# A change to a kernel

A Trainium2 kernel in raw Bass for eight cores. Each change is traced through the code before it is run; then its result is given, and at the end why.

## The inputs

From the reference program:

~~~python
kernel_name = 'mk_macaron_d1_jaxref_r4_f9b17d'
~~~

The reference program's inputs, by name, type and shape, before any split over the cores:

~~~text
L0_attn_x: float32 [4, 512, 512]
L0_attn_Wq: float32 [2048, 512]
L0_attn_Wk: float32 [2048, 512]
L0_attn_Wv: float32 [2048, 512]
L0_attn_Wa: float32 [2048, 512]
L0_attn_ba: float32 [2048]
L0_attn_Wb: float32 [16, 512]
L0_attn_bb: float32 [16]
L0_attn_qconv_w: float32 [2048, 4]
L0_attn_qconv_b: float32 [2048]
L0_attn_kconv_w: float32 [2048, 4]
L0_attn_kconv_b: float32 [2048]
L0_attn_vconv_w: float32 [2048, 4]
L0_attn_vconv_b: float32 [2048]
L0_attn_Wg: float32 [2048, 512]
L0_attn_Wo: float32 [512, 2048]
L0_attn_ln_w: float32 [128]
L0_attn_ln_b: float32 [128]
L0_ffn_lut: float32 [16]
L0_ffn_gate_idx: int32 [1376, 512]
L0_ffn_up_idx: int32 [1376, 512]
L0_ffn_down_idx: int32 [512, 1376]
~~~

## The kernel

This version passes the check below. Parts that the changes do not touch are left out, as marked.

~~~python
from contextlib import ExitStack
import concourse.bass as bass
from concourse import mybir
F32 = mybir.dt.float32
F32R = mybir.dt.float32r
BF16 = mybir.dt.bfloat16
I32 = mybir.dt.int32
U8 = mybir.dt.uint8
U16 = mybir.dt.uint16
ALU = mybir.AluOpType
ACT = mybir.ActivationFunctionType
CORES = 8
P = 128
B, T, HID = 4, 512, 512
H, D, K = 16, 128, 4
N = H
INTER, LUT = 1376, 16
KH = HID // P
# ... lines 19 to 22 left out
TL = T * B // CORES
TO = TL // P
SUP, BLK = 32, 8
NB = SUP // BLK
NSUP = T // SUP
# ... lines 28 to 30 left out
GU_AT = [2 * KH * P * o for o in range(OT)]
GU = sum(2 * KH * rows(o) for o in range(OT))
WD = OT * HID
def mid(ap, axis, n):
# ... lines 35 to 37 left out
    return a.broadcast_to(shape)
def after(eng, sem, n):
    if n > 0:
        eng.wait_ge(sem, n)
class Space:
    def __init__(self, nc, ctx, tag):
        self.nc, self.ctx, self.tag = nc, ctx, tag
    def sb(self, name, shape, dt=F32):
        return self.ctx.enter_context(self.nc.sbuf_tensor(f"{self.tag}_{name}", shape, dt))
    def ps(self, name, n=1, shape=(P, 512), dt=F32):
        t = [self.ctx.enter_context(self.nc.psum_tensor(f"{self.tag}_{name}{j}", list(shape), dt)) for j in range(n)]
        return t if n > 1 else t[0]
    def sem(self, name):
        return self.ctx.enter_context(self.nc.semaphore(f"{self.tag}_{name}"))
    def sems(self, name, n):
        return [self.sem(f"{name}{j}") for j in range(n)]
# ... lines 54 to 58 left out
def row_stats(dve, x, n, st, mv, ve, stats):
# ... lines 60 to 65 left out
    dve.tensor_scalar(ve[:, :], mv[:, :, 1], EPS, None, ALU.add).then_inc(stats, 1)
def row_norm(dve, x, n, mv, rstd, xn, xn_done):
    for t in range(n):
        dve.tensor_scalar(xn[:, t, :], x[:, t, :], mv[:, t, 0:1], rstd[:, t:t + 1], ALU.subtract, ALU.mult)\
# ... lines 70 to 72 left out
SHIFTS = [shift for _, shift in DROP] + [-BASE * BYTE]
ACT_CAND = 3
def quantised_ffn(nc, xt, ident, x, lut, idx_d, gu_d, wd_d, W, w, w_in):
    with ExitStack() as ctx:
        s_ = Space(nc, ctx, "f1")
# ... lines 78 to 98 left out
        po01, po23, pgu, bits = (s_.ps(n, 1, (P, PIECE)) for n in ("po01", "po23", "pgu", "bits"))
# ... lines 100 to 102 left out
        idx_in = s_.sems("idx_in", 2)
# ... lines 104 to 114 left out
        stored = s_.sems("stored", 2)
# ... lines 116 to 148 left out
        def _(sp):
# ... lines 150 to 153 left out
            sp.dma_start(lut_sb[:, :], lut.rearrange("(o k) -> o k", o=1).broadcast_to([P, LUT])).then_inc(lut_in, 16)
# ... lines 155 to 157 left out
            for p in range(1, PIECES + 1):
# ... lines 159 to 164 left out
                if p == 1:
                    for h in range(2):
                        sp.dma_start(w[h][:, :, :, :], W[h]).then_inc(w_in[h], 16)
# ... lines 168 to 170 left out
        def _(pool):
# ... lines 172 to 179 left out
        def _(pe):
# ... lines 181 to 207 left out
        def _(act):
            def shifted(out, src, scale, by):
                b = SHIFTS.index(by)
                return act.activation(out, src, ACT.Identity, bias=shift[:, b:b + 1], scale=scale)
# ... lines 212 to 244 left out
            for p in range(PIECES):
# ... lines 246 to 251 left out
                if p == 0:
                    for k in range(KH):
                        act.wait_ge(tp_done, k + 1)
                        act.activation(xnT[:, k, :], po[k][:, :], ACT.Copy).then_inc(tp_free, 1)
# ... lines 256 to 259 left out
        def _(dve):
# ... lines 261 to 286 left out
            def hidden(o):
# ... lines 288 to 290 left out
                dve.tensor_tensor(hT[0:m, o, :], sil[0:m, :], pu[0:m, :], ALU.mult).then_inc(h_done, 1)
# ... lines 292 to 312 left out
            for t in range(TT):
                dve.wait_ge(o_done, TT * (WP - 1) + t + 1)
                dve.scalar_tensor_tensor(xt[:, t, :], po[t][:, :], 0.5, xt[:, t, :], ALU.mult, ALU.add).then_inc(y_done, 1)
MATS = "kvqag"
BACK = K // 2 * 2
def projections(nc, xt, ident, w, w_in, x1, live, k_d, v_d, a_d, q_d, g_d, b_d, W, cw_d, ba, Wb, bb):
    with ExitStack() as ctx:
        s_ = Space(nc, ctx, "pr")
# ... lines 321 to 342 left out
        pp = s_.ps("pp", RP)
        tp = s_.ps("tp", 2)
        par_in = s_.sem("par_in")
        out = s_.sems("out", 2)
# ... lines 347 to 353 left out
        UNITS = [(h, m) for h in range(H) for m in MATS]
        NCONV, NSIG = 3, 2
        def cols(m):
# ... lines 357 to 363 left out
        def conv_of(n):
            yt = y[conv_no(n) % RY]
            src = yt[:, BACK:BACK + TL] if UNITS[n][1] == "q" else yt[:, :]
            return src.rearrange("p (c t) -> p c t", t=SUP)
        block = ctx.enter_context(nc.Block())
        @block.sync
        def _(sp):
            sp.dma_start(wb[:, :, :], Wb.rearrange("(k p) h -> p k h", p=P)).then_inc(par_in, 16)
            sp.dma_start(bbc[:, :], bb.rearrange("(h o) -> h o", o=1)).then_inc(par_in, 16)
            sp.dma_start(liv[:, :], live.rearrange("(o t) -> o t", o=1).broadcast_to([H, T])).then_inc(par_in, 16)
# ... lines 374 to 380 left out
            for i in range(H // HC):
                hs = slice(i * HC, (i + 1) * HC)
# ... lines 383 to 394 left out
        def _(pool):
# ... lines 396 to 406 left out
        def _(pe):
# ... lines 408 to 420 left out
            for n, (h, m) in enumerate(UNITS):
# ... lines 422 to 428 left out
                lo, hi = cols(m)
                i = MATS.index(m)
                passes = [(p[h % 2][:, i, k, :], q[:, k, lo:hi]) for k in range(KH) for p, q in ((wl, xh), (wh, xl), (wh, xh))]
                for j, (p, q) in enumerate(passes):
                    last = pe.matmul(pp[n % RP][:, 0:hi - lo], p, q, start=(j == 0), stop=(j == len(passes) - 1))
                last.then_inc(proj_done, 1)
        @block.scalar
        def _(act):
            def load_w(h):
                after(act, wl_done, M * (h - 1))
                act.dma_start(w[h % 2][:, :, :, :], W[h]).then_inc(w_in[h % 2], 16)
            def split_w(n):
# ... lines 441 to 443 left out
                act.activation(wh[h % 2][:, i, :, :], w[h % 2][:, i, :, :], ACT.Copy).then_inc(wh_done, 1)
            for n in range(M):
                split_w(n)
            for k in range(KH):
                act.wait_ge(tp_done, k + 1)
                act.activation(xh[:, k, :], tp[k % 2][:, :], ACT.Copy).then_inc(xh_done, 1)
                act.activation(xnT[:, k, :], tp[k % 2][:, :], ACT.Copy).then_inc(tp_free, 1)
# ... lines 451 to 456 left out
            for n, (h, m) in enumerate(UNITS):
# ... lines 458 to 460 left out
                lo, hi = cols(m)
                p = pp[n % RP][:, 0:hi - lo]
                if m in "kvq":
                    i = MATS.index(m)
                    after(act, silu_done, conv_no(n) - RY + 1)
                    act.activation(y[conv_no(n) % RY][:, 0:hi - lo], p, ACT.Identity,
# ... lines 467 to 481 left out
        def _(dve):
# ... lines 483 to 491 left out
            dve.tensor_tensor(be[:, 0, :], be[:, 1, :], liv[:, :], ALU.mult).then_inc(b_done, 1)
            dve.wait_ge(b_done, 1)
            dve.tensor_scalar(be[:, 1, :], be[:, 0, :], -1.0 / D, None, ALU.mult).then_inc(b_done, 1)
            def silu(n):
                dve.wait_ge(gate_done, conv_no(n) + 1)
                r = res_of(*UNITS[n])
                dve.tensor_tensor(r, r, conv_of(n), ALU.mult).then_inc(silu_done, 1)
            for n, (h, m) in enumerate(UNITS):
# ... lines 500 to 503 left out
                i, lo, hi = MATS.index(m), *cols(m)
                wdt = hi - lo
# ... lines 506 to 508 left out
                for j in range(1, K):
                    if j > 1:
                        dve.wait_ge(taps, (K - 2) * c + j - 1)
                    ins = dve.scalar_tensor_tensor(yt[:, j:wdt], p[:, 0:wdt - j], cw[:, h, i, K - 1 - j:K - j], yt[:, j:wdt],
                                                   ALU.mult, ALU.add)
# ... lines 514 to 516 left out
def scan(nc, k_d, v_d, a_d, q_d, b_d, o, al_d):
    with ExitStack() as ctx:
        s_ = Space(nc, ctx, "sc")
        GR = 2
        HG = N // GR
        HEADS = [slice(g * HG, (g + 1) * HG) for g in range(GR)]
        TILE = P // SUP
        TG = HG // TILE
        CB = HG * BLK
        two = lambda name, shape: [s_.sb(f"{name}{u}", shape) for u in range(2)]
        k, v, a = (two(x, [P, N, SUP]) for x in "kva")
        b = two("b", [P, 2, N, SUP])
        kbq = two("kbq", [P, 2, N, SUP])
        r = two("r", [P, N, SUP])
        Dp = two("Dp", [P, NB, N, BLK + 1, BLK + 1])
        suf = two("suf", [P, NB + 1, N])
        KROW = [N * sum(BLK - 1 - i for i in range(s)) for s in range(BLK)]
        QROW = [N * sum(BLK - i for i in range(s)) for s in range(BLK + 1)]
        KP, QP = KROW[BLK - 1], QROW[BLK]
        kk = s_.sb("kk", [P, NB, KP])
        G = two("G", [P, NB, KP])
# ... lines 538 to 544 stand in the diff
        wS = two("wS", [CB, D])
        wF = two("wF", [P, TG, D])
        X = [s_.sb(f"X{g}", [CB, NB - 1, 2, HG * (SUP - BLK)]) for g in range(GR)]
        kx = s_.sb("kx", [P, NB, N, BLK])
        XF = [s_.sb(f"XF{g}", [P, TG, 2, TILE * SUP]) for g in range(GR)]
        kS = two("kS", [P, GR * TG, D])
        S = two("S", [P, HG, D])
        aT = s_.sb("aT", [N, D])
        Ab = s_.sb("Ab", [P, N, D])
        ident = s_.sb("ident", [P, P])
        ones = s_.sb("ones", [P, P])
        busy = s_.sb("busy", [P, 512], BF16)
        mask = s_.sb("mask", [CB, HG])
        mask_t = s_.sb("mask_t", [P, TILE])
        pG = s_.ps("pG")
        pZ = s_.ps("pZ", GR)
# ... lines 561 to 577 stand in the diff
        def is_q(c):
            return c >= QSUP
        def nq(c):
            return max(0, c - QSUP)
        def loads(c):
            return 16 * sum(5 if is_q(i) else 4 for i in range(c % 2, c + 1, 2))
        def blocks(ap):
            return ap.rearrange("p n (j t) -> p j n t", j=NB)
        CH = 2 * BLK
        CHAIN = NB * CH
        DP = BLK + NB
        XS = GR * (NB - 1)
        XALL = XS + GR
        ROWS = TILE
        WFS = 2
        LAST = NSUP - 1
        al_no = lambda c: GR + (2 * GR + 1) * c
        kt_no = lambda c, g: g if c == 0 else al_no(c - 1) + 1 + g
        wf_no = lambda c, g: al_no(c) + 1 + GR + g
        def x_no(c, p):
            return p if c == 0 else XS + XALL * (c - 1) + p + min(p // 2, GR)
# ... lines 599 to 601 left out
        def grams(c, p):
            qs = [("q", c, Q_AT[p])] if p in Q_AT and is_q(c) else []
            ks = [("k", c + 1, K_AT[p])] if p in K_AT and c < LAST else []
            return qs + ks
        GRAMS = [("k", 0, j) for j in range(NB)] + [m for c in range(NSUP) for p in range(XALL if c < LAST else XS) for m in grams(c, p)]
        G_NO = {m: i for i, m in enumerate(GRAMS)}
        def gram_bank(m):
            kind, c, i = m
            if kind == "k":
                return kk[:, i, :], G[c % 2][:, i, :], pG[:, 0:KP]
            if i == 0:
                return kq[:, :, 0:QROW[1]], Gq[c % 2][:, :, 0:QROW[1]], pG[:, :].rearrange("p (j x) -> p j x", j=NB)
            return kq[:, i - 1, QROW[1]:], Gq[c % 2][:, i - 1, QROW[1]:], pG[:, 0:QP - QROW[1]]
        def pc(g, c, j):
# ... lines 616 to 621 stand in the diff
            return pZ[g][:, :].rearrange("p (i n t) -> p i n t", i=2, t=SUP)
        FILL_START, FILL_CROSS = 8, 3
        FILLS, FILLQ = (4, 4, 4, 4, 4, 4, 8, 12), (2, 1, 0, 0, 0, 0, 4, 7)
        UPDATES = ({7: ((0, 0), (0, 1)), 0: ((0, 2), (0, 3)), 1: ((1, 0), (1, 1)), 2: ((1, 2), (1, 3))},
                   {7: [(0, i) for i in range(TILE)], 1: [(1, i) for i in range(TILE)]})
        def updates(c, p):
            of = c if p >= XS else c - 1
            return [(of, i, r_) for i, r_ in UPDATES[is_q(of)].get(p, ()) if 0 <= of < LAST - 1]
        def keys(eng, c):
            u = c % 2
            eng.wait_ge(in_done[u], loads(c))
            if c >= 2:
                eng.wait_ge(x_mm, x_no(c - 2, XS - 1) + 1)
                if c >= 3:
                    eng.wait_ge(x_mm, xf_no(c - 3, GR - 1) + 1)
                for g in range(GR):
                    after(eng, z_mm[g], c - 2)
            eng.tensor_tensor(kbq[u][:, 0, :, :], k[u][:, :, :], b[u][:, 1, :, :], ALU.mult).then_inc(kb_done, 1)
# ... lines 640 to 642 left out
            kv, kbv = blocks(k[u][:, :, :]), blocks(kbq[u][:, 0, :, :])
            for s in range(BLK - 1):
                m = BLK - 1 - s
                ins = eng.tensor_tensor(kk[:, :, KROW[s]:KROW[s + 1]].rearrange("p j (n t) -> p j n t", n=N),
                                         kbv[:, :, :, s + 1:], kv[:, :, :, s:s + 1].broadcast_to([P, NB, N, m]), ALU.mult)
            ins.then_inc(kk_done, 1)
        @block.sync
        def _(sp):
            def load(c):
                u = c % 2
                if c >= 2:
# ... lines 654 to 657 left out
                    sp.wait_ge(x_mm, xf_no(c - 2, GR - 1) + 1)
                    sp.wait_ge(t_mm, kt_no(c - 2, GR - 1) + 1)
                    if is_q(c - 2):
                        sp.wait_ge(kq_done, nq(c - 1))
                        for g in range(GR):
                            sp.wait_ge(z_mm[g], c - 1)
                for dst, src in ((k, k_d), (a, a_d), (v, v_d)):
                    sp.dma_start(dst[u][:, :, :], src[:, c]).then_inc(in_done[u], 16)
                sp.dma_start(b[u][:, :, :, :], b_d[c:c + 1].broadcast_to([P, 2, N, SUP])).then_inc(in_done[u], 16)
                if is_q(c):
                    sp.dma_start(kbq[u][:, 1, :, :], q_d[:, c - QSUP]).then_inc(in_done[u], 16)
            load(0)
            for c in range(NSUP):
                if c < LAST:
                    load(c + 1)
                    sp.wait_ge(t_out, al_no(c) + 1)
                    sp.dma_start(al_d[c], aT[:, :]).then_inc(al_st, 16)
                    sp.wait_ge(al_st, 16 * (c + 1))
                    for g in range(GR):
                        after(sp, s_dec[g], c)
                    sp.dma_start(Ab[:, :, :], al_d[c:c + 1].broadcast_to([P, N, D])).then_inc(al_ld, 16)
        @block.gpsimd
        def _(pool):
            identity_step(pool, ident, consts)
            pool.memset(ones[:, :], 1.0).then_inc(consts, 1)
            pool.memset(mask[:, :], 1.0).then_inc(consts, 1)
            pool.wait_ge(consts, 4)
            pool.affine_select(out=mask[:, :], in_=mask[:, :], compare_op=ALU.is_ge, fill=0.0, base=0,
                               pattern=[[-BLK, HG]], channel_multiplier=1).then_inc(consts, 1)
            pool.wait_ge(consts, 5)
            pool.affine_select(out=mask[:, :], in_=mask[:, :], compare_op=ALU.is_ge, fill=0.0, base=BLK - 1,
                               pattern=[[BLK, HG]], channel_multiplier=-1).then_inc(consts, 1)
# ... lines 690 to 692 left out
                               pattern=[[-SUP, TILE]], channel_multiplier=1).then_inc(consts, 1)
            pool.wait_ge(consts, 8)
            pool.affine_select(out=mask_t[:, :], in_=mask_t[:, :], compare_op=ALU.is_ge, fill=0.0, base=SUP - 1,
                               pattern=[[SUP, TILE]], channel_multiplier=-1).then_inc(consts, 1)
            pool.wait_ge(consts, CONSTS)
            pool.wait_ge(cleared, CLEARED)
            def decays(c):
                u = c % 2
                if c >= 2:
                    for g in range(GR):
# ... lines 703 to 709 stand in the diff
                for s in range(BLK, 0, -1):
                    av = blocks(a[u][:, :, :])[:, :, :, s - 1:s]
                    after(pool, dp_step, n if s < BLK else 0)
                    pool.tensor_tensor(Dp[u][:, :, :, s - 1, s:], Dp[u][:, :, :, s, s:],
                                       av.broadcast_to([P, NB, N, BLK + 1 - s]), ALU.mult).then_inc(dp_step, 1)
                    n += 1
                pool.tensor_tensor(r[u][:, :, :], v[u][:, :, :], b[u][:, 0, :, :], ALU.mult).then_inc(r_done, 1)
                for j in range(NB - 1, -1, -1):
                    pool.wait_ge(dp_step, n)
                    pool.tensor_tensor(suf[u][:, j, :], suf[u][:, j + 1, :], Dp[u][:, j, :, 0, BLK], ALU.mult).then_inc(dp_step, 1)
                    n += 1
            def queries(c):
                u = c % 2
                if nq(c):
                    pool.wait_ge(G_mm, G_NO["q", c - 1, NB] + 1)
                for s in range(BLK):
                    m = BLK - s
                    ins = pool.tensor_tensor(kq[:, :, QROW[s]:QROW[s + 1]].rearrange("p j (n t) -> p j n t", n=N),
                                             blocks(kbq[u][:, 1, :, :])[:, :, :, s:],
                                             blocks(k[u][:, :, :])[:, :, :, s:s + 1].broadcast_to([P, NB, N, m]), ALU.mult)
                ins.then_inc(kq_done, 1)
            def q_pairs(c):
                u = c % 2
                pool.wait_ge(G_out, G_NO["q", c, NB] + 1)
                for s in range(BLK):
                    f = Gq[u][:, :, QROW[s]:QROW[s + 1]].rearrange("p j (n t) -> p j n t", n=N)
                    pool.tensor_tensor(f, f, Dp[u][:, :, :, s + 1, s + 1:], ALU.mult).then_inc(dq_done, 1)
            def o_mult(c):
                u = c % 2
# ... lines 739 to 745 stand in the diff
                        ins = pool.tensor_tensor(f, f, e.broadcast_to([P, hi - lo, N, BLK - s]), ALU.mult)
                        if hi == NB:
                            ins.then_inc(om_done, 1)
            def state_decay(c, g):
                pool.wait_ge(al_ld, 16 * (c + 1))
                pool.wait_ge(z_mm[g], c + 1)
                after(pool, s_sum[g], ROWS * c)
                pool.tensor_tensor(S[g][:, :, :], S[g][:, :, :], Ab[:, HEADS[g], :], ALU.mult).then_inc(s_dec[g], 1)
            decays(0)
            pool.wait_ge(kk_done, 1)
            keys(pool, 1)
            for c in range(NSUP):
                if c and is_q(c - 1):
                    q_pairs(c - 1)
                    o_mult(c - 1)
                if c < LAST:
                    decays(c + 1)
                if c < LAST - 1:
                    state_decay(c, 0)
                if c < LAST and is_q(c + 1):
# ... lines 766 to 768 left out
                if c < LAST - 1:
                    state_decay(c, 1)
            q_pairs(LAST)
            o_mult(LAST)
        @block.tensor
        def _(pe):
            def gram(m):
                kind, c, i = m
                if i == 0:
                    pe.wait_ge(kk_done if kind == "k" else kq_done, c + 1 if kind == "k" else nq(c) + 1)
                src, _, bank = gram_bank(m)
                after(pe, G_out, G_NO[m])
                pe.matmul(bank, ones[:, :], src, start=True, stop=True).then_inc(G_mm, 1)
            def turn(no, srcs):
                after(pe, t_out, no)
                for i, src in enumerate(srcs):
                    rows_ = src.shape[1]
                    last = pe.transpose(pT[0:rows_, i * D:(i + 1) * D], src, ident[:, :])
                last.then_inc(t_mm, 1)
            def tiles(t, first):
                return [t[:, first + TILE * i:first + TILE * (i + 1), :].rearrange("p n t -> p (n t)") for i in range(TG)]
            def k_tiles(c, g):
                pe.wait_ge(in_done[c % 2], loads(c))
                turn(kt_no(c, g), tiles(k[c % 2], g * HG))
# ... lines 793 to 795 left out
            def cross(c, j, g):
# ... lines 797 to 801 left out
                after(pe, x_out, x_no(c, GR * j + g))
                for i in range(1 + is_q(c)):
                    last = pe.matmul(pX[0:CB, i * HG * rem:(i + 1) * HG * rem], kx[:, j, HEADS[g], :].rearrange("p n t -> p (n t)"),
                                     kbq[u][:, i, HEADS[g], (j + 1) * BLK:], start=True, stop=True)
                last.then_inc(x_mm, 1)
            def cross_super(c, g):
                Q = 1 + is_q(c + 1)
                after(pe, x_out, xf_no(c, g))
                for t in range(TG):
                    hs = slice(g * HG + t * TILE, g * HG + (t + 1) * TILE)
                    for i in range(Q):
                        at = (t * Q + i) * P
                        last = pe.matmul(pX[:, at:at + P], k[c % 2][:, hs, :].rearrange("p n t -> p (n t)"),
                                         kbq[(c + 1) % 2][:, i, hs, :], start=True, stop=True)
                last.then_inc(x_mm, 1)
            def z_start(c, g):
                u = c % 2
                pe.wait_ge(kb_done, c + 1)
                pe.wait_ge(in_done[u], loads(c))
                after(pe, s_sum[1], ROWS * (c - 2) + ROWS)
                if c >= 2:
                    pe.wait_ge(zf[g], NB * (c - 1))
                for n in range(HG):
                    last = pe.matmul(zbank(g)[:, 0:1 + is_q(c), n, :], S[g][:, n, :],
                                     kbq[u][:, 0:1 + is_q(c), g * HG + n, :], start=True, stop=True)
                last.then_inc(z_mm[g], 1)
# ... lines 828 to 834 stand in the diff
                w = (1 + is_q(c)) * HG * (SUP - (j + 1) * BLK)
                pe.matmul(pC[g][:, 0:w], wS[g][:, :], X[g][:, j, :, :].rearrange("p i x -> p (i x)")[:, 0:w],
                          start=True, stop=True).then_inc(c_mm[g], 1)
            def correct_super(c, g):
# ... lines 839 to 845 stand in the diff
                    last = pe.matmul(pc(g, c, NB - 1)[:, :, t * TILE:(t + 1) * TILE, :], wF[g][:, t, :], XF[g][:, t, 0:Q, :],
                                     start=True, stop=True)
                last.then_inc(c_mm[g], 1)
            def update(c, g, i):
                if g == 0 and i < 2:
                    pe.wait_ge(zf[i], NB * (c + 1))
                elif i < 2:
                    pe.wait_ge(s_sum[0], ROWS * c + i + 3)
                else:
                    pe.wait_ge(s_sum[g], ROWS * c + i - 1)
                at = slice(SUP * i, SUP * (i + 1))
                pe.wait_ge(s_dec[g], c + 1)
                pe.matmul(u_bank(i), ident[:, :], S[g][:, i::TILE, :], start=True, stop=False)
                for t in range(TG):
                    last = pe.matmul(u_bank(i)[:, t * D:(t + 1) * D], kS[c % 2][at, g * TG + t, :], wF[g][at, t, :],
# ... lines 861 to 868 stand in the diff
            for g in range(GR):
                k_tiles(0, g)
            for m in GRAMS[0:NB]:
                gram(m)
            for p in range(XS):
                cross(0, p // GR, p % GR)
                stay_busy(FILL_CROSS)
            for c in range(NSUP):
                more = c < LAST
                for p in range(XALL if more else XS):
                    j, g = p // GR, p % GR
# ... lines 880 to 886 left out
                    if j < NB - 1 and more:
# ... lines 888 to 890 left out
                    if p == 0 and more:
# ... lines 892 to 894 left out
                    if more and p in (3, 5):
                        z_start(c + 1, p // 4)
                    if more and p in (4, 5):
                        k_tiles(c + 1, p - 4)
                    if more and p in (1, 3):
                        cross_super(c, p // 2)
                    stay_busy((FILLQ if is_q(c) else FILLS)[p])
        @block.scalar
        def _(act):
            def copy_G(m):
                kind, c, i = m
                _, dst, src = gram_bank(m)
                act.wait_ge(G_mm, G_NO[m] + 1)
                for g in range(GR):
                    if kind == "k":
                        after(act, chain[g], CHAIN * (c - 1))
                if kind == "q":
                    after(act, o_step, BLK * (nq(c) - 1))
                act.activation(dst, src, ACT.Copy).then_inc(G_out, 1)
            def turn(no, dst, n=TG, lanes=P):
                act.wait_ge(t_mm, no + 1)
                act.activation(dst, pT[0:lanes, 0:n * D], ACT.Copy).then_inc(t_out, 1)
            def copy_k(c, g):
                after(act, u_mm[g], ROWS * (c - 1))
                turn(kt_no(c, g), kS[c % 2][:, g * TG:(g + 1) * TG, :].rearrange("p t d -> p (t d)"))
# ... lines 920 to 922 left out
            def order_k(c):
# ... lines 924 to 926 left out
                act.activation(kx[:, :, :, :], blocks(k[c % 2][:, :, :]), ACT.Copy).then_inc(kx_done, 1)
            def masked(dst, src, mask_, ins_of):
                for n in range(mask_.shape[1]):
                    ins = act.activation(dst[..., n, :], src[..., n, :], ACT.Copy, scale=mask_[:, n:n + 1])
                ins.then_inc(ins_of, 1)
            def x_mask(c, j, g):
                Q, rem = 1 + is_q(c), SUP - (j + 1) * BLK
                w = Q * HG * rem
                act.wait_ge(x_mm, x_no(c, GR * j + g) + 1)
# ... lines 936 to 941 stand in the diff
                after(act, c_mm[g], NB * c)
                masked(XF[g][:, :, 0:Q, :].rearrange("p t i (n s) -> p t i n s", n=TILE),
                       pX[:, 0:TG * Q * P].rearrange("p (t i n s) -> p t i n s", t=TG, i=Q, n=TILE), mask_t, x_out)
            def copy_state(c, g, i):
                act.wait_ge(u_mm[g], ROWS * c + i + 1)
                act.activation(S[g][:, i::TILE, :], u_bank(i).rearrange("p (t d) -> p t d", d=D), ACT.Copy).then_inc(s_sum[g], 1)
            act.wait_ge(consts, CONSTS)
            act.wait_ge(cleared, CLEARED)
            order_k(0)
            for g in range(GR):
# ... lines 952 to 954 left out
            for p in range(XS):
                x_mask(0, p // GR, p % GR)
            for c in range(NSUP):
                more = c < LAST
                if more:
                    order_k(c + 1)
                for p in range(XALL if more else XS):
                    j, g = p // GR, p % GR
                    if j < NB - 1:
                        act.wait_ge(w_mm[g], (NB - 1) * c + j + 1)
                        after(act, c_mm[g], NB * c + j)
                        act.activation(wS[g][:, :], pC[g][0:CB, 0:D], ACT.Copy).then_inc(w_out[g], 1)
# ... lines 967 to 972 stand in the diff
                        x_mask(c + 1, j, g)
                    for m in grams(c, p)[1:]:
                        copy_G(m)
                    if p == 0 and more:
                        copy_decays(c)
                    for u in updates(c, p):
                        copy_state(*u)
                    if more and p in (4, 5):
                        copy_k(c + 1, p - 4)
                    if more and p in (1, 3):
                        xf_mask(c, p // 2)
        @block.vector
        def _(dve):
            def k_pairs(c, s):
                u, m = c % 2, BLK - 1 - s
                if s == 0:
                    dve.wait_ge(dp_step, DP * (c + 1))
                    dve.wait_ge(G_out, G_NO["k", c, NB - 1] + 1)
                f = G[u][:, :, KROW[s]:KROW[s + 1]].rearrange("p j (n t) -> p j n t", n=N)
                dve.tensor_tensor(f, f, Dp[u][:, :, :, s + 1, s + 1:BLK], ALU.mult).then_inc(dg_done, 1)
            def at(c, j):
# ... lines 994 to 1075 stand in the diff
                dve.memset(suf[u][:, :, :], 1.0).then_inc(cleared, 1)
                dve.memset(S[u][:, :, :], 0.0).then_inc(cleared, 1)
            dve.wait_ge(cleared, CLEARED)
            keys(dve, 0)
            for s in range(BLK - 1):
                k_pairs(0, s)
            LEAD = 4
            def spare(c):
                w = {}
# ... lines 1085 to 1095 stand in the diff
                    put(c > 0 and is_q(c - 1), (1 + i // 4, "second", 1 + i % 4), o_add, c - 1, i)
                return w
            for c in range(NSUP):
                more = c < LAST
                work = spare(c)
                def between(*key):
                    for fn, args in work.get(key, ()):
                        fn(*args)
                for j in range(NB):
                    begin(c, 0, j)
                    for s in range(LEAD):
                        mult(c, 0, j, s)
                        between(j, "first", 2 * s)
                        add(c, 0, j, s)
                        between(j, "first", 2 * s + 1)
                    if j < NB - 1:
                        carry(c, 0, j)
                    begin(c, 1, j)
                    between(j, "both", 0)
                    for s in range(LEAD, BLK - 1):
                        mult(c, 0, j, s)
                        mult(c, 1, j, s - LEAD)
                        add(c, 0, j, s)
                        add(c, 1, j, s - LEAD)
                    mult(c, 1, j, LEAD - 1)
                    if j < NB - 1 or more:
                        finish(c, 0, j)
                    add(c, 1, j, LEAD - 1)
                    if j < NB - 1:
                        carry(c, 1, j)
                    for s in range(LEAD, BLK - 1):
                        mult(c, 1, j, s)
                        between(j, "second", 2 * (s - LEAD))
                        add(c, 1, j, s)
                        between(j, "second", 2 * (s - LEAD) + 1)
                    if j < NB - 1 or more:
                        finish(c, 1, j)
                    between(j, "second", 6)
            for s in range(BLK):
                o_add(LAST, s)
def out_ffn(nc, o, g_d, x1, out, Wo, lnw_d, lnb_d, gu_d, wd_d):
    with ExitStack() as ctx:
        s_ = Space(nc, ctx, "ou")
        C = TL // SUP
        wo = s_.sb("wo", [P, H, HID])
        gu = s_.sb("gu", [P, GU])
        wd = s_.sb("wd", [P, OT, HID])
        g = s_.sb("g", [P, C, N, SUP])
        og = s_.sb("og", [P, N, TL])
        R = 2
        sq = [s_.sb(f"sq{j}", [P, N, SUP]) for j in range(R)]
        COLS = N * SUP // P
# ... lines 1148 to 1163 left out
        busy = s_.sb("busy", [P, 512], BF16)
        FILL0, FILL1, FILL2 = 4, 1, 14
        pm = s_.ps("pm", 2)
        pv = s_.ps("pv", 2)
        pr = s_.ps("pr")
        po = s_.ps("po", 2)
        pt = s_.ps("pt")
# ... lines 1171 to 1182 left out
        def _(sp):
# ... lines 1184 to 1195 left out
        def _(pool):
            identity_step(pool, ident, consts_done)
            pool.memset(half[:, :], -0.5).then_inc(consts_done, 1)
            pool.memset(avg[:, :], 1.0 / D).then_inc(consts_done, 1)
            pool.memset(busy[:, :], 1.0).then_inc(consts_done, 1)
            pool.wait_ge(consts_done, 5)
            for i in range(2):
                pool.wait_ge(e_done, i + 1)
                h = slice(i * C // 2 * COLS, (i + 1) * C // 2 * COLS)
                pool.tensor_tensor(rs[:, h], ve[:, h], half[:, :].broadcast_to([P, C // 2 * COLS]), ALU.pow).then_inc(r_done, 1)
# ... lines 1206 to 1209 left out
        def _(pe):
            def stay_busy(n, bank):
                for _ in range(n):
                    pe.matmul(bank[:, :], busy[:, 0:P], busy[:, :], start=True, stop=True)
# ... lines 1214 to 1216 left out
            def var(c):
                pe.wait_ge(sq_done, c + 1)
                for i in range(COLS):
                    at = c * COLS + i
                    last = pe.matmul(pr[:, at:at + 1], flat(sq[c % R][:, :, :])[:, i * P:(i + 1) * P], avg[:, 0:1],
                                     start=True, stop=True)
                last.then_inc(v_done, 1)
            def spread(c):
                pe.wait_ge(r_done, 1 + c // (C // 2))
                after(pe, n_done, c - 1)
                for i in range(COLS):
                    at = c * COLS + i
                    last = pe.matmul(pv[c % 2][:, i * P:(i + 1) * P], rs[:, at:at + 1].broadcast_to([P, P]), ident[:, :],
# ... lines 1230 to 1258 left out
            for a in range(OT):
                m = rows(a)
                after(pe, h_done, a - 1)
                for mat, (bank, s) in enumerate(((pm, gate_done), (pv, up_done))):
                    for k in range(KH):
                        at = GU_AT[a] + (mat * KH + k) * m
                        last = pe.matmul(bank[a % 2][0:m, 0:TL], gu[:, at:at + m], xnT[:, k, :], start=(k == 0), stop=(k == KH - 1))
# ... lines 1266 to 1274 left out
        def _(act):
# ... lines 1276 to 1287 left out
            for k in range(KH):
                act.wait_ge(tp_done, k + 1)
                act.activation(xnT[:, k, :], (pt, pr)[k % 2][:, 0:TL], ACT.Copy).then_inc(tp_free, 1)
# ... lines 1291 to 1296 left out
        def _(dve):
# ... lines 1298 to 1301 left out
            def scale(c):
                dve.wait_ge(rb_done, c + 1)
                oc = flat(o[:, c, :, :])
                dve.tensor_tensor(oc, oc, pv[c % 2][:, :], ALU.mult).then_inc(n_done, 1)
            def gate(c):
                dve.wait_ge(a_done, c + 1)
                dve.tensor_tensor(og[:, :, c * SUP:(c + 1) * SUP], o[:, c, :, :], g[:, c, :, :], ALU.mult).then_inc(og_done, 1)
            for c in range(C):
                centre(c)
                if c % (C // 2) == C // 2 - 1:
                    dve.wait_ge(v_done, c + 1)
                    h = slice((c + 1 - C // 2) * COLS, (c + 1) * COLS)
                    dve.tensor_scalar(ve[:, h], pr[:, h], EPS * D, None, ALU.add).then_inc(e_done, 1)
# ... lines 1315 to 1321 left out
            for t in range(TO):
                dve.wait_ge(p_done, t + 1)
                dve.tensor_tensor(x[:, t, :], x[:, t, :], po[t][:, :], ALU.add).then_inc(x2_done, 1)
# ... lines 1325 to 1329 left out
                dve.tensor_scalar(va[:, t:t + 1], mv[:, t, 1:2], EPS, None, ALU.add).then_inc(stats, 1)
                dve.wait_ge(rstd_done, t + 1)
                dve.tensor_scalar(xn[:, t, :], x[:, t, :], mv[:, t, 0:1], rstd[:, t:t + 1], ALU.subtract, ALU.mult)\
                   .then_inc(xn_done, 1)
            for a in range(OT):
# ... lines 1335 to 1337 left out
                dve.tensor_tensor(hT[0:m, a, :], sil[a % 2][0:m, :], pv[a % 2][0:m, 0:TL], ALU.mult).then_inc(h_done, 1)
            for t in range(TO):
                dve.wait_ge(o_done, t + 1)
                dve.scalar_tensor_tensor(x[:, t, :], po[t][:, :], 0.5, x[:, t, :], ALU.mult, ALU.add).then_inc(y_done, 1)
def program(nc, t):
# ... lines 1343 to 1347 left out
    b_d, al_d = scratch("b_d", [NSUP, 2, N, SUP]), scratch("al_d", [NSUP, N, D])
    with ExitStack() as ctx:
        s_ = Space(nc, ctx, "ab")
        xt, ident = s_.sb("xt", [P, TT, HID]), s_.sb("ident", [P, P])
        w, w_in = [s_.sb(f"w{j}", [P, len(MATS), KH, P]) for j in range(2)], s_.sems("w_in", 2)
        quantised_ffn(nc, xt, ident, t["x"], t["lut"], t["idx"], gu_d, wd_d, t["W"], w, w_in)
        projections(nc, xt, ident, w, w_in, x1, t["live"], k_d, v_d, a_d, q_d, g_d, b_d, t["W"], t["conv"], t["ba"], t["Wb"], t["bb"])
# ... lines 1355 to 1357 left out
def kernel(**inputs):
# ... lines 1359 to 1361 left out
    g = {k.split("_", 2)[2]: np.asarray(v) for k, v in inputs.items()}
# ... lines 1363 to 1366 left out
    per_head = lambda W: W.reshape(H, D, KH, P).transpose(0, 3, 2, 1)
    conv = np.stack([np.concatenate([g[n + "conv_w"], g[n + "conv_b"][:, None]], axis=1).reshape(H, D, K + 1) for n in "kvq"], axis=2)
    shared = {
        "lut": g["lut"], "idx": np.concatenate(pieces, axis=1),
        "W": np.stack([per_head(g["W" + m]) for m in MATS], axis=2),
        "conv": conv.transpose(1, 0, 2, 3), "ba": g["ba"].reshape(H, D).T, "Wb": g["Wb"].T, "bb": g["bb"],
        "Wo": g["Wo"].T.reshape(H, D, HID).transpose(1, 0, 2), "ln_w": g["ln_w"], "ln_b": g["ln_b"],
# ... lines 1374 to 1388 left out
~~~

## The check

Each version is built for the chip and then run in the instruction-level simulator with its race detector on. The run must end, and the outputs must be finite and agree with the reference within bounds. A version can fail by a data race, a semaphore race, a deadlock, NaN or inf, wrong values, a read of memory that it has not written, or a refusal by the build. The simulator fills memory that was never written with NaN and refuses most reads of bytes that still belong to an earlier tile.

## Change 1, to the kernel above

~~~diff
--- before.py
+++ after.py
@@ -538,7 +538,7 @@
         kq = s_.sb("kq", [P, NB, QP])
         Gq = two("Gq", [P, NB, QP])
         tmp = two("tmp", [P, HG, BLK])
-        z = two("z", [P, 2, HG, SUP])
+        z0 = s_.sb("z0", [P, HG, BLK])
         zt = two("zt", [P, 2, HG, SUP])
         W = two("W", [P, NB - 1, HG, BLK])
         WF = two("WF", [P, HG, SUP])
@@ -561,17 +561,18 @@
         pC = s_.ps("pC", GR)
         pX = s_.ps("pX")
         pT = s_.ps("pT")
-        pW = s_.ps("pW")
+        pR = s_.ps("pR")
         sem, sems = s_.sem, s_.sems
         consts, cleared = sem("consts"), sem("cleared")
-        CONSTS, CLEARED = 9, 9
+        CONSTS, CLEARED = 9, 8
         in_done = sems("in_done", 2)
         kb_done, r_done, kk_done, dp_step, kq_done = (sem(x) for x in ("kb_done", "r_done", "kk_done", "dp_step", "kq_done"))
         G_mm, G_out, x_mm, x_out, kx_done = (sem(x) for x in ("G_mm", "G_out", "x_mm", "x_out", "kx_done"))
         t_mm, t_out, al_st, al_ld = (sem(x) for x in ("t_mm", "t_out", "al_st", "al_ld"))
         dg_done, dq_done = sem("dg_done"), sem("dq_done")
         z_mm, w_mm, w_out, c_mm, u_mm = (sems(x, GR) for x in ("z_mm", "w_mm", "w_out", "c_mm", "u_mm"))
-        chain, w_done, wf_done, zf, c_used = (sems(x, GR) for x in ("chain", "w_done", "wf_done", "zf", "c_used"))
+        chain, w_done, wf_done, zf, z_add = (sems(x, GR) for x in ("chain", "w_done", "wf_done", "zf", "z_add"))
+        r_out = sems("r_out", GR)
         s_dec, s_sum, os_done = (sems(x, GR) for x in ("s_dec", "s_sum", "os_done"))
         om_done, o_step = sem("om_done"), sem("o_step")
         block = ctx.enter_context(nc.Block())
@@ -616,6 +617,11 @@
             c, rem = (c, SUP - (j + 1) * BLK) if j < NB - 1 else (c + 1, SUP)
             w = (1 + is_q(c)) * HG * rem
             return pC[g][:, 0:w].rearrange("p (i n t) -> p i n t", i=1 + is_q(c), n=HG)
+        def solved(g, c, j):
+            at = (2 * g + (NB * c + j) % 2) * CB
+            return pR[:, at:at + CB].rearrange("p (n t) -> p n t", t=BLK)
+        def incoming(g, c, j):
+            return pc(g, c, j - 1) if j else pc(g, c - 1, NB - 1)
         def u_bank(i):
             return pZ[i % 2][:, 0:TG * D]
         def zbank(g):
@@ -703,7 +709,7 @@
                         pool.wait_ge(wf_done[g], WFS * (c - 1))
                         pool.wait_ge(zf[g], NB * (c - 1))
                         if is_q(c - 2):
-                            pool.wait_ge(os_done[g], nq(c - 1))
+                            pool.wait_ge(os_done[g], NB * nq(c - 1))
                     pool.wait_ge(t_mm, al_no(c - 2) + 1)
                 pool.wait_ge(in_done[u], loads(c))
                 n = DP * c
@@ -739,7 +745,7 @@
                 pool.wait_ge(dq_done, BLK * nq(c + 1))
                 for lo, hi in ((0, NB),) if c < LAST else ((0, NB - 1), (NB - 1, NB)):
                     for g in range(GR):
-                        pool.wait_ge(chain[g], CHAIN * c + CH * hi)
+                        pool.wait_ge(r_out[g], NB * nq(c) + hi)
                     for s in range(BLK):
                         f = Gq[u][:, lo:hi, QROW[s]:QROW[s + 1]].rearrange("p j (n t) -> p j n t", n=N)
                         e = blocks(r[u][:, :, :])[:, lo:hi, :, s:s + 1]
@@ -828,7 +834,9 @@
             def correct(c, g, j):
                 n = NB * c + j
                 pe.wait_ge(w_done[g], (NB - 1) * c + j + 1)
-                after(pe, c_used[g], n)
+                pe.wait_ge(zf[g], n + 1)
+                if is_q(c):
+                    pe.wait_ge(os_done[g], NB * nq(c) + j + 1)
                 pe.transpose(pC[g][0:CB, 0:D], W[g][:, j, :, :].rearrange("p n t -> p (n t)"), ident[:, :]).then_inc(w_mm[g], 1)
                 pe.wait_ge(x_out, x_no(c, GR * j + g) + 1)
                 pe.wait_ge(w_out[g], (NB - 1) * c + j + 1)
@@ -839,7 +847,8 @@
                 Q = 1 + is_q(c + 1)
                 pe.wait_ge(wf_done[g], WFS * (c + 1))
                 turn(wf_no(c, g), tiles(WF[g], 0))
-                after(pe, c_used[g], NB * c + NB - 1)
+                if is_q(c):
+                    pe.wait_ge(os_done[g], NB * nq(c + 1))
                 pe.wait_ge(x_out, xf_no(c, g) + 1)
                 pe.wait_ge(t_out, wf_no(c, g) + 1)
                 for t in range(TG):
@@ -861,8 +870,8 @@
                                      start=False, stop=(t == TG - 1))
                 last.then_inc(u_mm[g], 1)
             def stay_busy(n):
-                for _ in range(n):
-                    pe.matmul(pW[:, :], busy[:, 0:P], busy[:, :], start=True, stop=True)
+                for _ in range(2 * n):
+                    pe.matmul(pT[:, TG * D:], busy[:, 0:P], busy[:, TG * D:], start=True, stop=True)
             pe.wait_ge(consts, CONSTS)
             pe.wait_ge(cleared, CLEARED)
             stay_busy(FILL_START)
@@ -936,6 +945,9 @@
                 after(act, c_mm[g], NB * (c - 1) + j + 1)
                 split = lambda ap: ap.rearrange("p (i n t) -> p i n t", i=Q, n=HG)
                 masked(split(X[g][:, j, :, :].rearrange("p i x -> p (i x)")[:, 0:w]), split(pX[0:CB, 0:w]), mask, x_out)
+            def copy_r(c, g, j):
+                act.wait_ge(chain[g], CHAIN * c + CH * (j + 1))
+                act.activation(r[c % 2][:, HEADS[g], j * BLK:(j + 1) * BLK], solved(g, c, j), ACT.Copy).then_inc(r_out[g], 1)
             def xf_mask(c, g):
                 Q = 1 + is_q(c + 1)
                 act.wait_ge(x_mm, xf_no(c, g) + 1)
@@ -967,6 +979,8 @@
                     else:
                         after(act, u_mm[g], ROWS * c)
                         turn(wf_no(c, g), wF[g][:, :, :].rearrange("p t d -> p (t d)"))
+                    if is_q(c) and j < NB:
+                        copy_r(c, g, j)
                     for m in grams(c, p)[:1]:
                         copy_G(m)
                     if j < NB - 1 and more:
@@ -994,82 +1008,81 @@
                 return CHAIN * c + CH * j
             def begin(c, g, j):
                 u, n, Q = c % 2, at(c, j), is_q(c)
-                cols = slice(j * BLK, (j + 1) * BLK)
-                rb = r[u][:, HEADS[g], cols]
+                rb, rp = r[u][:, HEADS[g], j * BLK:(j + 1) * BLK], solved(g, c, j)
                 if j == 0 and g == 0:
                     dve.wait_ge(r_done, c + 1)
+                src = z0[:, :, :]
                 if c or j:
-                    m = NB * c + j
-                    add = pc(g, c, j - 1) if j else pc(g, c - 1, NB - 1)
-                    zr = lambda ap: ap[:, 0:1 + Q, :, j * BLK:]
+                    m, zc = NB * c + j, incoming(g, c, j)
                     dve.wait_ge(c_mm[g], m)
                     dve.wait_ge(zf[g], m)
-                    dve.tensor_tensor(zr(z[g]), zr(zt[g]), add, ALU.add).then_inc(c_used[g], 1)
-                    dve.wait_ge(c_used[g], m)
-                src = z[g][:, 0, :, cols]
+                    dve.tensor_tensor(zc, zt[g][:, 0:1 + Q, :, j * BLK:], zc, ALU.add).then_inc(z_add[g], 1)
+                    dve.wait_ge(z_add[g], m)
+                    src = zc[:, 0, :, 0:BLK]
+                if NB * c + j >= 2:
+                    after(dve, r_out[g], NB * nq(c) + j - 1 if Q else 0)
                 after(dve, chain[g], n)
-                dve.tensor_tensor(tmp[g][:, :, :], src, Dp[u][:, j, HEADS[g], 0, 0:BLK], ALU.mult).then_inc(chain[g], 1)
+                dve.tensor_tensor(rp, src, Dp[u][:, j, HEADS[g], 0, 0:BLK], ALU.mult).then_inc(chain[g], 1)
                 dve.wait_ge(chain[g], n + 1)
-                dve.tensor_tensor(rb, rb, tmp[g][:, :, :], ALU.add).then_inc(chain[g], 1)
+                dve.tensor_tensor(rp, rb, rp, ALU.add).then_inc(chain[g], 1)
+                if Q:
+                    dve.tensor_tensor(o[:, nq(c), HEADS[g], j * BLK:(j + 1) * BLK], zc[:, 1, :, 0:BLK], Dp[u][:, j, HEADS[g], 0, 1:],
+                                      ALU.mult).then_inc(os_done[g], 1)
             def mult(c, g, j, s):
                 u, m, n = c % 2, BLK - 1 - s, at(c, j) + 2 + 2 * s
                 f = G[u][:, j, KROW[s] + g * HG * m:KROW[s] + (g + 1) * HG * m].rearrange("p (n t) -> p n t", n=HG)
                 if j == 0 and s == 0:
                     dve.wait_ge(dg_done, (BLK - 1) * (c + 1))
                 dve.wait_ge(chain[g], n)
-                dve.tensor_tensor(tmp[g][:, :, 0:m], f, r[u][:, HEADS[g], j * BLK + s:j * BLK + s + 1].broadcast_to([P, HG, m]),
+                dve.tensor_tensor(tmp[g][:, :, 0:m], f, solved(g, c, j)[:, :, s:s + 1].broadcast_to([P, HG, m]),
                                   ALU.mult).then_inc(chain[g], 1)
             def add(c, g, j, s):
-                u, m, n = c % 2, BLK - 1 - s, at(c, j) + 2 + 2 * s
-                rb = r[u][:, HEADS[g], j * BLK + s + 1:(j + 1) * BLK]
+                m, n = BLK - 1 - s, at(c, j) + 2 + 2 * s
+                rb = solved(g, c, j)[:, :, s + 1:]
                 dve.wait_ge(chain[g], n + 1)
-                dve.tensor_tensor(rb, rb, tmp[g][:, :, 0:m], ALU.add).then_inc(chain[g], 1)
+                dve.tensor_tensor(rb, tmp[g][:, :, 0:m], rb, ALU.add).then_inc(chain[g], 1)
             def finish(c, g, j):
                 u = c % 2
-                src, dec = r[u][:, HEADS[g], j * BLK:(j + 1) * BLK], Dp[u][:, j, HEADS[g], 1:, BLK]
+                src, dec = solved(g, c, j), Dp[u][:, j, HEADS[g], 1:, BLK]
                 dve.wait_ge(chain[g], at(c, j + 1))
                 if j < NB - 1:
                     after(dve, w_mm[g], (NB - 1) * (c - 1) + j + 1)
                     after(dve, wf_done[g], WFS * c)
-                    dve.tensor_tensor(W[g][:, j, :, :], src, dec, ALU.mult).then_inc(w_done[g], 1)
+                    dve.tensor_tensor(W[g][:, j, :, :], dec, src, ALU.mult).then_inc(w_done[g], 1)
                 else:
-                    dve.tensor_tensor(WF[g][:, :, j * BLK:], src, dec, ALU.mult).then_inc(wf_done[g], 1)
+                    dve.tensor_tensor(WF[g][:, :, j * BLK:], dec, src, ALU.mult).then_inc(wf_done[g], 1)
             def carry(c, g, j):
                 Q = is_q(c)
                 rem = SUP - (j + 1) * BLK
                 A = mid(mid(Dp[c % 2][:, j, HEADS[g], 0, BLK], 2, rem), 1, 1 + Q)
-                after(dve, c_used[g], NB * c + j)
-                dve.tensor_tensor(zt[g][:, 0:1 + Q, :, (j + 1) * BLK:], z[g][:, 0:1 + Q, :, (j + 1) * BLK:], A, ALU.mult)\
-                   .then_inc(zf[g], 1)
+                zn = zt[g][:, 0:1 + Q, :, (j + 1) * BLK:]
+                if c or j:
+                    dve.tensor_tensor(zn, A, incoming(g, c, j)[:, :, :, BLK:], ALU.mult).then_inc(zf[g], 1)
+                else:
+                    dve.memset(zn, 0.0).then_inc(zf[g], 1)
             def carry_super(c, g):
                 Q = is_q(c + 1)
                 A = mid(mid(suf[c % 2][:, 0, HEADS[g]], 2, SUP), 1, 1 + Q)
                 dve.wait_ge(z_mm[g], c + 1)
-                dve.wait_ge(c_used[g], NB * c + NB - 1)
+                dve.wait_ge(z_add[g], NB * c + NB - 1)
                 dve.tensor_tensor(zt[g][:, 0:1 + Q, :, :], zbank(g)[:, 0:1 + Q], A, ALU.mult).then_inc(zf[g], 1)
             def to_end(c, g):
                 dve.wait_ge(w_done[g], (NB - 1) * (c + 1))
                 after(dve, t_mm, wf_no(c - 1, g) + 1 if c else 0)
                 dst = WF[g][:, :, 0:SUP - BLK].rearrange("p n (j s) -> p j n s", s=BLK)
                 dve.tensor_tensor(dst, W[g][:, :, :, :], mid(suf[c % 2][:, 1:NB, HEADS[g]], 3, BLK), ALU.mult).then_inc(wf_done[g], 1)
-            def o_state(c, g):
-                u = c % 2
-                dve.wait_ge(c_used[g], NB * c + NB - 1)
-                dve.tensor_tensor(blocks(o[:, nq(c), HEADS[g], :]), blocks(z[g][:, 1, :, :]), Dp[u][:, :, HEADS[g], 0, 1:],
-                                  ALU.mult).then_inc(os_done[g], 1)
             def o_add(c, s):
                 u = c % 2
                 ov = blocks(o[:, nq(c), :, :])[:, :, :, s:]
                 if s == 0:
                     for g in range(GR):
-                        dve.wait_ge(os_done[g], nq(c + 1))
+                        dve.wait_ge(os_done[g], NB * nq(c + 1))
                 dve.wait_ge(om_done, BLK * nq(c) + s + 1)
                 after(dve, o_step, BLK * nq(c) + s)
                 dve.tensor_tensor(ov, ov, Gq[u][:, :, QROW[s]:QROW[s + 1]].rearrange("p j (n t) -> p j n t", n=N),
                                   ALU.add).then_inc(o_step, 1)
             dve.memset(busy[:, :], 1.0).then_inc(cleared, 1)
-            for g in range(GR):
-                dve.memset(z[g][:, :, :, :], 0.0).then_inc(cleared, 1)
+            dve.memset(z0[:, :, :], 0.0).then_inc(cleared, 1)
             for u in range(2):
                 diagonal = Dp[u][:, :, :, :, :].rearrange("p j n s t -> p (j n) (s t)")[:, :, ::BLK + 2]
                 dve.memset(diagonal, 1.0).then_inc(cleared, 1)
@@ -1085,11 +1098,10 @@
                 def put(cond, key, fn, *args):
                     if cond:
                         w.setdefault(key, []).append((fn, args))
-                Q, more = is_q(c), c < LAST
+                more = c < LAST
                 for g, phase in enumerate(("first", "second")):
                     put(more, (3, phase, 1), to_end, c, g)
                     put(more, (3, phase, 3), carry_super, c, g)
-                    put(Q, (3, phase, 4), o_state, c, g)
                 for i in range(BLK - 1):
                     put(more, (3, "second", 2 + min(i, 4)), k_pairs, c + 1, i)
                 for i in range(BLK):
~~~

### Trace

1. The hunks in order.
 - Buffers: `z` (two [P,2,HG,SUP]) goes and one `z0` [P,HG,BLK] comes. SBUF shrinks.
 - PSUM: `pW` becomes `pR`. `CLEARED` goes 9→8. `c_used` becomes `z_add`, and `r_out` is new.
 - Helpers: `solved` (a slot in pR) and `incoming` (a pC view).
 - Pool: the `os_done` wait becomes `NB * nq(c - 1)`, and `o_mult` waits on `r_out` instead of `chain`.
 - PE: `correct` and `correct_super` wait on `zf`/`os_done`. `stay_busy` writes the upper part of pT.
 - ACT: `copy_r` is added and called in the p loop.
 - DVE: `begin`, `mult`, `add`, `finish` and `carry` work in pR and pC. `o_state` is folded into `begin`. The `z` memsets become one.

2. Clears. The increments are `busy` 1, `z0` 1, and per u in 0..1 `diagonal`, `suf` and `S`, 6. The total is 8, equal to `CLEARED`. `z0` is written before its only read, in `begin(0, g, 0)`, because DVE waits `cleared` first.

3. PSUM space. The tensors are pG, pZ×2, pC×2, pX, pT and pR, eight banks as before. `solved` offsets are (2g + parity)·CB with CB = 8·8 = 64, so the highest end is 256 of 512 columns. Each g and parity has its own 64 columns.

4. Operand legality. Does any DVE instruction take two PSUM tensors? `zc = zt + zc` has one. `rp = src * Dp` has pC only, and `rp = rb + rp` has pR only. `mult` takes SBUF G and pR, `add` takes SBUF tmp and pR, `finish` takes SBUF dec and pR, and `carry` takes A and pC. All have one, in fp32. The Trainium skill (PSUM) allows at most one PSUM tensor input, so this closes.

5. Lifetime of pC. `correct(c,g,j)` overwrites pC[g] by a transpose. Its readers after the in-place add are the `rp` multiply, `carry` and the `o` multiply. The first is covered by `w_done` (it follows `chain` at(c,j+1)). The second is covered by `pe.wait_ge(zf[g], n + 1)`, since the carry of block n is increment n+1. The third is covered by `os_done[g] >= NB*nq(c)+j+1`. In `correct_super`, `wf_done` and `os_done >= NB*nq(c+1)` cover block 3, which has no carry read of pC. This closes.

6. `zt`. `carry` overwrites zt after `begin` waited `z_add >= m`. `carry_super` waits `z_add >= NB*c+3`, the value from `begin(c,g,3)`. For c=j=0 `carry` is a memset to 0, which matches the former zero `z`. `zc` is unbound in `begin` only at c=j=0, and `if Q` would need `is_q(0)`. `QSUP` stands in an omitted line, but the kernel's halves make supers 0.. non-query, so nothing printed contradicts that.

7. Slot reuse in pR. Block b overwrites the slot of b−2. Is `finish(b-2)` complete? `begin(b)` waits `c_mm[g] >= b`, which needs `correct(b-1)` and `w_done` (or `wf_done` at a super boundary) past b−2. Is `copy_r(b-2)` complete? The wait is `NB*nq(c)+j-1`, exactly the count that includes b−2. At the first query super, j=0 and j=1 give −1 and 0, which `after` skips, and no copies are owed then. This closes by address.

8. Banks, not addresses. `copy_r` on ACT reads pR once `chain[0]` reaches the end of block j. DVE then continues with `add(c,1,...)` writes in the same bank, with no wait on `r_out[0]` for that copy until two blocks later. The two are unordered on one bank × quadrant. Likewise `turn` on ACT reads `pT[0:lanes, 0:n * D]` (columns 0..255) after `t_mm`, while PE can run `stay_busy` into `pT[:, 256:]` with no `t_out` wait. The Trainium skill (PSUM) says any two engines on one bank × quadrant at once collide, even on disjoint columns. The removed `pW` had kept the busy work apart. The byte ranges never overlap, so whether this is reported depends on two accesses meeting in time and on a check by bank. It is a possible fault.

9. Count of `r_out`. ACT calls `copy_r(c, g, j)` inside `for p in range(XALL if more else XS)`, with `j, g = p // GR, p % GR`. XS = 2·3 = 6 and XALL = 8.
 - For c < LAST: p = 0..7, j = 0..3, so 4 copies per g.
 - For c = LAST = 15: p = 0..5, j = 0..2, so 3 copies per g.

 The guard `j < NB` is always true and adds no trip. Is `copy_r(LAST, g, 3)` issued elsewhere? After the p loop the printed ACT code ends at `xf_mask(c, p // 2)` and the next line is `@block.vector`, and the diff inserts nothing there. Only `copy_r` increments `r_out`.

10. Consumers of that count. `o_mult(LAST)` on Pool loops over `((0, NB-1), (NB-1, NB))`. With q = nq(LAST), the first part waits `r_out[g] >= 4q + 3` and is met. The second waits `r_out[g] >= 4q + 4`. Total increments are 4q from the earlier query supers plus 3, so 4q + 3. With QSUP = 8, q = 7: 31 arrive and 32 are awaited. Whatever QSUP is, the wait is one short.

 Could Pool skip it? `o_mult(LAST)` is called unconditionally as its last work, and the wait stands before the s loop. DVE then runs `for s in range(BLK): o_add(LAST, s)`, which waits `om_done >= BLK*nq(c)+s+1`. That increment comes only when `hi == NB`, after the unmet wait. DVE therefore stops too, and the block never ends. The old wait, `chain[g] >= CHAIN*c + CH*hi`, was fed by DVE for j=3 of the last super and had no such gap.

11. Earlier progress. Does anything stall sooner? `begin(c,g,j)` waits `r_out` of b−2. ACT issues that copy before the `w_out` or `t_out` of b−1, which `c_mm` already demands. `begin(LAST,g,3)` needs only 4q + 2. `copy_r` waits `chain` at the end of its own block, which DVE reaches without later ACT work. No earlier cycle appears. Pool's r writes in `decays(c)` follow `o_mult(c-2)`, which waited `r_out`, so r is safe.

12. Weighing. The missing fourth copy of the last super leaves Pool at `r_out[g] >= 4q + 4` with only 4q + 3 posted, and DVE behind it, on every schedule. The shared banks pR and pT come earlier in time but need overlap in time and a check by bank, so they rank second. The forecast is a hang near the end of the scan.

Verdict before the run: it deadlocks (chance of passing: 3 in 100).

### Result

The version failed with a data race.

~~~text
PsumBankConflict: PSUM bank conflict (core 0): Activation READ(sc_pT0) and the earlier PE WRITE(sc_pT0) both use PSUM bank 6, partitions 0-31, and nothing orders them: the earlier instruction is PE instruction #1206 and engine Activation is only synchronized with PE instructions through #1198.
Prior Instruction I-5149 :  PE Matmult out=[dt.float32@sc_pT0_set+256:[[512, 128], [1, 256]]] in=[dt.bfloat16@sc_busy_set+256:[[512, 128], [1, 256]], dt.bfloat16@sc_busy_set:[[512, 128], [1, 128]]] start_tensor_calc=True stop_tensor_calc=True tile_size=(128, 128) tile_position=(0, 0) 
Current Instruction I-8699 : ACT Activation wait:S[sc_t_mm]>=3 out=[dt.float32@sc_aT_set:[[128, 16], [1, 128]]] in=[dt.float32@sc_pT0_set:[[512, 16], [1, 128]], 0, 1, 0] func=ActivationFunctionType.Copy  update:S[sc_t_out]++1
~~~

## Trying a fix

Step 8 found it: fills reach `sc_pT0` behind the turn behind `t_mm` 3, before Activation reads it. Fills must await every issued turn's `t_out`. Step 8's pR clash and step 10's missing count need `copy_r` on DVE, pR's only other user, for every query block.

~~~diff
--- before.py
+++ after.py
@@ -786,5 +786,7 @@
                 after(pe, G_out, G_NO[m])
                 pe.matmul(bank, ones[:, :], src, start=True, stop=True).then_inc(G_mm, 1)
+            turns = []
             def turn(no, srcs):
+                turns.append(no)
                 after(pe, t_out, no)
                 for i, src in enumerate(srcs):
@@ -871,4 +873,5 @@
                 last.then_inc(u_mm[g], 1)
             def stay_busy(n):
+                after(pe, t_out, len(turns) if n else 0)
                 for _ in range(2 * n):
                     pe.matmul(pT[:, TG * D:], busy[:, 0:P], busy[:, TG * D:], start=True, stop=True)
@@ -946,7 +949,4 @@
                 split = lambda ap: ap.rearrange("p (i n t) -> p i n t", i=Q, n=HG)
                 masked(split(X[g][:, j, :, :].rearrange("p i x -> p (i x)")[:, 0:w]), split(pX[0:CB, 0:w]), mask, x_out)
-            def copy_r(c, g, j):
-                act.wait_ge(chain[g], CHAIN * c + CH * (j + 1))
-                act.activation(r[c % 2][:, HEADS[g], j * BLK:(j + 1) * BLK], solved(g, c, j), ACT.Copy).then_inc(r_out[g], 1)
             def xf_mask(c, g):
                 Q = 1 + is_q(c + 1)
@@ -980,6 +980,4 @@
                         after(act, u_mm[g], ROWS * c)
                         turn(wf_no(c, g), wF[g][:, :, :].rearrange("p t d -> p (t d)"))
-                    if is_q(c) and j < NB:
-                        copy_r(c, g, j)
                     for m in grams(c, p)[:1]:
                         copy_G(m)
@@ -1052,4 +1050,7 @@
                 else:
                     dve.tensor_tensor(WF[g][:, :, j * BLK:], dec, src, ALU.mult).then_inc(wf_done[g], 1)
+            def copy_r(c, g, j):
+                dve.wait_ge(chain[g], at(c, j + 1))
+                dve.tensor_copy(r[c % 2][:, HEADS[g], j * BLK:(j + 1) * BLK], solved(g, c, j)).then_inc(r_out[g], 1)
             def carry(c, g, j):
                 Q = is_q(c)
@@ -1133,4 +1134,6 @@
                     if j < NB - 1 or more:
                         finish(c, 0, j)
+                    if is_q(c):
+                        copy_r(c, 0, j)
                     add(c, 1, j, LEAD - 1)
                     if j < NB - 1:
@@ -1143,4 +1146,6 @@
                     if j < NB - 1 or more:
                         finish(c, 1, j)
+                    if is_q(c):
+                        copy_r(c, 1, j)
                     between(j, "second", 6)
             for s in range(BLK):
~~~

Each fill now starts after ACT has copied every turn issued, and the next ACT read of pT waits for a later PE turn. All accesses to pR stay on DVE, and `r_out` reaches four per query super, the last included. The new risk is a cycle through the fill's wait: ACT's copies of step p need only PE work ahead of that step's fill, as far as printed. Left-out PE lines, likely using `turn` for the decays, remain the main doubt. Chance of passing: 82 in 100.

The patched version failed with a data race.

~~~text
RaceCondition: Single-core race (core 0)
WRITE(ou_busy) without proper synchronization with prior op WRITE(sc_Ab) that updates sc_al_ld to 240, but this WRITE only waited on sc_al_ld >= 224. The prior op is SDMA packets on HWDGE queue of SP (qSPDynamicHW) engines 0,1,2,3,4,5,6,7,8,9,10,11,12,13,14,15 (#167 on engine 0).
Prior Instruction I-3970 :  SP DMACopy wait:S[sc_s_dec1]>=14 out=[dt.float32@sc_Ab_set:[[2048, 128], [1, 2048]]] in=[dt.float32@al_d_set+28672:[[0, 128], [1, 2048]]] queue=qSPDynamicHW mode=Copy oob_is_err=True cce_op=AluOpType.bypass single_packet=False ant_dge_precooked=True  update:S[sc_al_ld]+=16
Current Instruction I-16994 :  PL Memset out=[dt.bfloat16@ou_busy_set:[[512, 128], [1, 512]]] mode=Const constant=16256  update:S[ou_consts_done]++1
~~~

### A second try, on top of the first

The pT conflict is gone, and a second fault that it hid now shows. SP issues the `Ab` broadcast for c = 0 to 14, so `sc_al_ld` reaches 240. Pool's `state_decay` runs only for c < LAST - 1, so its last wait is 16 * 14 = 224. The broadcast behind `sc_s_dec1` >= 14, from `al_d` offset 14 * 2048 = 28672, has no reader and no waiter. It can still be writing when `out_ffn` sets `ou_busy` at the same bytes. The kernel had that load before; change 1 likely moved it under `ou_busy` by shrinking `z` to `z0`, which shifts later tensors. The repair can end the load before the scan ends or not issue it. Since no printed line uses it, SP should skip the broadcast at c = LAST - 1; the store before it keeps its own wait.

~~~diff
--- before.py
+++ after.py
@@ -680,7 +680,8 @@
                     sp.dma_start(al_d[c], aT[:, :]).then_inc(al_st, 16)
                     sp.wait_ge(al_st, 16 * (c + 1))
-                    for g in range(GR):
-                        after(sp, s_dec[g], c)
-                    sp.dma_start(Ab[:, :, :], al_d[c:c + 1].broadcast_to([P, N, D])).then_inc(al_ld, 16)
+                    if c < LAST - 1:
+                        for g in range(GR):
+                            after(sp, s_dec[g], c)
+                        sp.dma_start(Ab[:, :, :], al_d[c:c + 1].broadcast_to([P, N, D])).then_inc(al_ld, 16)
         @block.gpsimd
         def _(pool):
~~~

With the broadcast at c = 14 skipped, `al_ld` ends at 224, which `state_decay(13, g)` awaits, so no `Ab` write outlives the scan. `s_dec` also ends at 14 and loses only an idle waiter. No value changes, because the super after c = 14 needs no further state. The risk is a left-out wait on `al_ld` for 240, which is unlikely, or another unawaited access exposed by the shifted layout or wrong values not yet compared. Chance of passing: 86 in 100.

The patched version passed the check.

The pass shows pT, pR, `r_out` and `Ab` acceptable to the check together; the hunks for pT, pR and `r_out` were only run together, and the patched version was not run on a chip. The patch cures both reported faults. Fills lose their overlap with ACT's turn copies, and `copy_r` moves from ACT to DVE. The first try's forecast guessed at left-out PE lines, the second's cause at the layout. The `al_d` store at c = 14 now has no printed reader and could go too.

## Why change 1 failed

The rule that decides the first fault is in the Trainium skill's PSUM page: engines are kept apart per bank × quadrant, whatever the columns. Before the change the fillers wrote `pW[:, :]`, which no other engine read, so `stay_busy` needed no wait.

The second fault falls under the rule for DMAs: the full completion count of a transfer says that its data has landed, and here Pool had waited for 224 of 240. A transfer that nobody awaits may still be writing when its SBUF bytes pass to a later tensor. The version before the change left the last `Ab` load unawaited too and passed, so likely the old layout, not a wait, kept those bytes apart from `out_ffn`'s early writes.

A chip would be harmed when the two accesses to pT overlap: a TensorE write against a ScalarE read raises `PSUM_COLLISION`, and colliding reads mostly return wrong data. The late `Ab` write could overwrite the 1.0 values in `ou_busy`.

The trace in hindsight. Step 8 had the exact pair, but left it at "whether this is reported depends on two accesses meeting in time", and step 12 ranked it second. The checker asks only whether anything orders the pair. Nothing did, on any schedule, and the pair stands in super 0, long before the last super.

The recount in steps 9 and 10 holds: ACT posts 4q + 3 copies and Pool waits for 4q + 4. That hang is real by the code but was not run. The patched version lacks it, since DVE calls `copy_r` for every query block, the last included.

The other pair of step 8, `copy_r` against DVE in `pR`, is by the same rule a second conflict, also not run. In the patched version all accesses to `pR` are on DVE.

Step 1 notes "SBUF shrinks" and follows it no further. A shifted layout calls for a look at every transfer without a waiter, and the last `Ab` load was one.

To carry over. When a change moves unwaited filler matmuls into a PSUM bank that another engine reads, look for a semaphore ordering each filler against each read, by bank and quadrant. If there is none, rank it as a certain report, ahead of a hang that comes later in the program. When a change resizes buffers, also check that the last load into each buffer has a waiter.
